# A change to a kernel

A Trainium2 kernel in raw Bass. Each change is traced through the code before it is run; then its result is given, and at the end why.

## The inputs

From the reference program:

~~~python
kernel_name = 'mk_adj_resnorm_d2_adj_r2_380c8d'
~~~

The reference program's inputs, by name, type and shape:

~~~text
x: float32 [2048, 512]
adj: float32 [2048, 2048]
L0_gnn_rel_pair_index: int32 [10000, 2]
L0_gnn_Wq: float32 [512, 512]
L0_gnn_bq: float32 [512]
L0_gnn_Wk: float32 [512, 512]
L0_gnn_bk: float32 [512]
L1_gnn_W_seq: float32 [512, 512]
L1_gnn_a1: float32 [32]
L1_gnn_a2: float32 [32]
L1_gnn_W_out: float32 [512, 512]
L1_gnn_b_out: float32 [512]
~~~

## The kernel

This version passes the check below. Parts that the changes do not touch are left out, as marked.

~~~python
from contextlib import ExitStack
import numpy as np
import concourse.bass as bass
from concourse import mybir
ALU = mybir.AluOpType
ACT = mybir.ActivationFunctionType
X = mybir.AxisListType.X
F32 = mybir.dt.float32
F16 = mybir.dt.float16
BF16 = mybir.dt.bfloat16
I32 = mybir.dt.int32
P = 128
class Stage:
    def __init__(self, sem, steps):
        self.sem, self.n, self.at = sem, len(steps), {s: i for i, s in enumerate(steps)}
    def after(self, turn, step):
        return turn * self.n + (self.at[step] + 1)
def two_layer_graph_attention(nc, x, adj, pairs, Wq, bq, Wk, bk, W_seq, a1, a2, W_out, b_out, out):
    N, D = x.shape
    E = pairs.shape[0]
    NB = N // P
    KT = D // P
    H0, H1 = 8, 16
    D0, D1 = D // H0, D // H1
    HW = D1 + 1
    ROW = H1 * HW
# ... lines 27 to 46 left out
    with ExitStack() as ctx:
        def sb(name, shape, dt=F32):
            return ctx.enter_context(nc.sbuf_tensor(name, shape, dt))
        def sem(name):
            return ctx.enter_context(nc.semaphore(name))
        def part(buf, off, shape, dt=F32):
            n = 1
            for s in shape:
                n *= s
            words = n * (4 if dt in (F32, I32) else 2) // 4
            ap = buf[:, off:off + words]
            if dt != F32:
                ap = ap.bitcast(dt)
            names = " ".join(f"a{i}" for i in range(len(shape)))
            return ap.rearrange(f"p ({names}) -> p {names}", **{f"a{i}": s for i, s in enumerate(shape[:-1])}) \
                if len(shape) > 1 else ap
        adjbuf = sb("adjT", [P, NB * N // 2])
        arenaA = sb("arenaA", [P, NB * ROW])
        arenaB = sb("arenaB", [P, NB * D])
        arenaC = sb("arenaC", [P, NB * D])
        stage = sb("stage", [P, 2 * N])
        halves = sb("halves", [P, N])
        ident = sb("ident", [P, P])
        identh = sb("identh", [P, P], F16)
        ones = sb("ones", [P, P])
        before = sb("before", [P, P])
        nearer = sb("nearer", [P, FEWER], F16)
        lower = sb("lower", [P, 1])
# ... lines 75 to 81 stand in the diff
        prf = sb("prf", [P, T, 2])
        aidx = sb("aidx", [P, T], I32)
        acode = sb("acode", [P, T])
        avals = part(prbuf, 0, [T])
        pos = acode
        gid = sb("gid", [P, 1])
        nval = sb("nval", [P, 4])
        nvali = sb("nvali", [P, 1], I32)
        c8 = sb("c8", [P, 2, 8])
# ... lines 91 to 93 left out
        attv = sb("attv", [P, 3, H0])
# ... lines 95 to 100 left out
        bq_row = part(arenaA, 7664, [D])
        pair_bias = (bq_row, bk_row[:])
# ... lines 103 to 123 left out
        Wa = sb("Wa", [P, KT, 2, H1])
        a12 = sb("a12", [P, 2, D1])
        ps = ctx.enter_context(nc.psum_tensor("ps", [P, 8, 512], F32))
# ... lines 127 to 129 left out
        x_in = part(arenaA, 0, [NB, D])
        WT = part(arenaA, 0, [2, KT, D])
        xso = part(arenaA, 4096, [2, D])
        xsoT = part(arenaA, 5120, [2, KT, P])
        key = part(arenaA, 6144, [N], F16)
        top = part(arenaA, 7168, [2, 64], F16)
        junk = part(arenaA, 7296, [P], F16)
        offdiag = part(arenaA, 7600, [P], F16)
        key0 = part(adjbuf, 13 * 1024, [N], F16)
        top0 = part(adjbuf, 12 * 1024, [2, 64], F16)
        junk0 = part(adjbuf, 12 * 1024 + 64, [P], F16)
        offdiag0 = part(adjbuf, 12 * 1024 + 128, [P], F16)
        over = sb("over", [P, NB])
        scan = part(arenaA, 7376, [2, T])
        qsb = part(arenaA, 5120, [D])
        prod = part(arenaA, 5632, [D])
        ohot8 = part(scores, 0, [8, P], F16)
        wide0 = part(arenaA, 6144, [N], F16)
        xwh = part(scores, NB * 2 * H1, [2, D], F16)
        diag2 = part(scores, 0, [2, FEWER])
        both = part(scores, 2 * FEWER, [P])
        dup = part(scores, 4 * FEWER, [FEWER])
        prior = part(scores, 5 * FEWER, [FEWER])
        diag = part(stage, 2176, [H0, FEWER])
        prod8 = part(stage, 2176, [H0, FEWER])
        xsplit = part(arenaB, 0, [2, NB, D], F16)
        x_late = part(arenaB, 0, [NB, D])
        x_soon = part(halves, 0, [4, D])
        Wraw = part(arenaC, 4096, [2, KT, D])
        ax = part(arenaC, 0, [NB, D])
        Wse = part(adjbuf, 14 * 1024, [KT, D])
        wtmp = part(adjbuf, 12 * 1024, [KT, H1, D1])
# ... lines 162 to 180 left out
        c_pr, c_w, c_b = sem("c_pr"), sem("c_w"), sem("c_b")
        c_x = [sem(f"c_x{q}") for q in range(4)]
        c_row = [sem("c_row0"), sem("c_row1")]
        c_av = [sem(f"c_av{k}") for k in range(2)]
        c_we, c_a12 = sem("c_we"), sem("c_a12")
        masks, cleared, idx_made = sem("masks"), sem("cleared"), sem("idx_made")
        high_done, low_done = sem("high_done"), sem("low_done")
        w_turned, w_evac_a = sem("w_turned"), sem("w_evac_a")
        row_cast, row_turned, row_evac, row_listed = (sem(n) for n in ("row_cast", "row_turned", "row_evac", "row_listed"))
# ... lines 190 to 196 stand in the diff
        a_gather, a_scatter = sem("a_gather"), sem("a_scatter")
        m_made, m_store, b_own, b_m = sem("m_made"), sem("m_store"), sem("b_own"), sem("b_m")
        w_made, w_store, c_gather = sem("w_made"), sem("w_store"), sem("c_gather")
        mx_made, e_made = sem("mx_made"), sem("e_made")
        again = [sem(f"again{q}") for q in range(4)]
        scaled, corr_laid, corr_made, summed = sem("scaled"), sem("corr_laid"), sem("corr_made"), sem("summed")
        var_made, root_made, x1_made = sem("var_made"), sem("root_made"), sem("x1_made")
        l1_load, wa_made = sem("l1_load"), sem("wa_made")
        x_turned, x_evac, seq_made, seq_saved, s12_saved = (
            sem(n) for n in ("x_turned", "x_evac", "seq_made", "seq_saved", "s12_saved"))
        s1_turned, s1_saved, s1_store = sem("s1_turned"), sem("s1_saved"), sem("s1_store")
        g_part, g_turned, g_diag, g_all = sem("g_part"), sem("g_turned"), sem("g_diag"), sem("g_all")
        args_made, exps_made = sem("args_made"), sem("exps_made")
        o_load, h_turned, h_evac, z_made, z_neg, z_exp, z_used = (
            sem(n) for n in ("o_load", "h_turned", "h_evac", "z_made", "z_neg", "z_exp", "z_used"))
        last_root, log_made, shift_made, fin_a = (sem(n) for n in ("last_root", "log_made", "shift_made", "fin_a"))
        bias_laid = sem("bias_laid")
# ... lines 214 to 220 stand in the diff
        A_pe = Stage(sem("A_pe"), [f"list{c}" for c in range(NCH)] + ["turn", "qk", "rows", "lead"])
        A_act = Stage(sem("A_act"), ["xT0", "xT1", "k"])
        B_dve = Stage(sem("B_dve"), ["cur", "idx", "hot", "mx", "d", "cap", "S", "one", "rec",
                                     "add", "end"])
        B_pe = Stage(sem("B_pe"), ["sum"])
        B_act = Stage(sem("B_act"), ["exp"])
        C_dve = Stage(sem("C_dve"), ["cur", "curS", "idx", "hot", "sp", "g", "nb", "w", "wx"]
                      + [f"add{b}" for b in range(NB)] + ["end"])
        C_pe = Stage(sem("C_pe"), [f"corr{b}" for b in range(NB)])
        A_pool = Stage(sem("A_pool"), ["first"])
        O1_pool = Stage(sem("O1_pool"), ["first"])
        O2_pool = Stage(sem("O2_pool"), ["first"])
        O1_dve = Stage(sem("O1_dve"), ["cur", "cidx", "end"])
        O2_dve = Stage(sem("O2_dve"), ["cur", "cidx", "blank", "keep", "rec", "end"])
        owner_zero, owner_clear = sem("owner_zero"), sem("owner_clear")
        B_pool = Stage(sem("B_pool"), ["first"])
        C_pool = Stage(sem("C_pool"), ["first"])
        L_dve = Stage(sem("L_dve"), ["seqh", "Fh"] + [f"{k}{j}" for j in range(NB) for k in ("t1_", "t2_", "p_")]
                      + ["rd", "hid", "end"])
        L_pe = Stage(sem("L_pe"), [f"j{j}" for j in range(NB)])
# ... lines 241 to 262 left out
        def how_many(eng):
            eng.wait_ge(nv_made, 1)
# ... lines 265 to 272 left out
        def bank(n, width=512):
            return ps[:, n, 0:width]
# ... lines 275 to 277 left out
        NW = 2 * KT
# ... lines 279 to 283 left out
        def last_half(c):
            return bank((7, 0)[c])[:, c * D // 2:(c + 1) * D // 2]
# ... lines 286 to 289 left out
        rows_of = part(arenaA, 0, [NB, ROW])
        seq = part(arenaA, 0, [NB, H1, HW])
# ... lines 292 to 294 left out
        Wx = part(stage, 0, [KT, 2, HC])
        xT = part(stage, 2304, [2, KT, P])
# ... lines 297 to 307 left out
        bad = sb("bad", [P, 4])
# ... lines 309 to 331 left out
        Wo = part(spare, 0, [KT, D])
        hT = part(spare, 2048, [2, KT, P])
# ... lines 334 to 342 left out
        def _(sp):
# ... lines 344 to 383 left out
            for k in range(KT - 1):
                load_wx(k, l1_load)
            send_row(NB - 1)
            load_wx(KT - 1, l1_load)
# ... lines 388 to 397 left out
            with sp.If(FEWER < count):
# ... lines 399 to 406 left out
                for k in range(KT):
# ... lines 408 to 442 left out
        def _(pool):
            g = nc.gpsimd
            g.memset(ident[:], 0.0).then_inc(masks, 1)
# ... lines 446 to 455 left out
            g.affine_select(out=ident[:], in_=ident[:], compare_op=ALU.not_equal, fill=1.0, base=0,
# ... lines 457 to 462 left out
            g.tensor_copy(identh[:], ident[:]).then_inc(masks, 1)
# ... lines 464 to 468 left out
                if t % GROUP == 0 and group >= 3:
                    pool.wait_ge(ax_made, group - 1)
                g.indirect_dma_start(out=avals[:, t:t + 1], out_offset=None, in_=adj_flat,
                                     in_offset=bass.IndirectOffsetOnAxis(ap=aidx[:, t:t + 1], axis=0)
                                     ).then_inc(c_av[group % 2], 16)
            g.memset(lower[:], 0.0).then_inc(masks, 1)
            pool.wait_ge(masks, 12)
            g.memset(lower[FEWER:P, :], -1.0).then_inc(masks, 1)
            pool.wait_ge(pair_step.sem, pair_step.after(0, "cur"))
# ... lines 478 to 484 stand in the diff
                pool.wait_ge(A_dve.sem, A_dve.after(u, "idx"))
                pass_gate(0, A_pool, "first")
                for w, src in ((0, x), (1, x)):
                    g.indirect_dma_start(out=xso[:, w, :], out_offset=None, in_=src,
                                         in_offset=bass.IndirectOffsetOnAxis(ap=curi[:, w:w + 1], axis=0)
                                         ).then_inc(a_gather, 16)
            def loop_put(u):
                pool.wait_ge(O1_dve.sem, O1_dve.after(u, "cidx"))
                pass_gate(1, O1_pool, "first")
# ... lines 494 to 507 left out
            def loop_c(u):
                pool.wait_ge(C_dve.sem, C_dve.after(u, "idx"))
                pass_gate(3, C_pool, "first")
                g.indirect_dma_start(out=xso[:, 1, :], out_offset=None, in_=x,
# ... lines 512 to 544 left out
        def _(pe):
# ... lines 546 to 555 left out
            def multiply(b, lo, hi):
                if lo == 0 and b < SENT:
                    pe.wait_ge(row_evac, 2 * (b + 1))
                if lo == 0 and b == 0:
                    pe.wait_ge(half_evac, 1)
                if lo == 0 and b >= SENT:
                    pe.wait_ge(row_sent[b % 2], sent(b))
                if lo == 0:
                    if b >= 2:
                        pe.wait_ge(ax_saved, b - 1)
                for j in range(lo, hi):
                    if b == 0:
                        pe.wait_ge(low_done, j + 1)
                    for w in range(2):
                        ins = t.matmul(bank(4 + b % 2), adjT[:, b, j, :], xsplit[:, w, j, :],
                                       start=(j == 0 and w == 0), stop=(j == NB - 1 and w == 1))
                if hi == NB:
                    ins.then_inc(ax_made, 1)
            def turn_weights(lo, hi):
                pe.wait_ge(c_w, 32)
                for g in range(lo, hi):
                    if g >= 2:
                        pe.wait_ge(w_evac_a, g - 1)
                    for n in range(4):
                        ins = t.transpose(bank(6 + g % 2)[:, n * P:(n + 1) * P],
                                          Wraw[:, g // KT, n, (g % KT) * P:(g % KT + 1) * P], ident[:])
                    ins.then_inc(w_turned, 1)
            def pair_offsets():
                pe.wait_ge(pair_step.sem, pair_step.after(0, "tot"))
                pe.wait_ge(w_evac_a, NW)
                t.matmul(ps[:, 6, 0:1], below[:], nval[:, 0:1], start=True, stop=True)
                t.matmul(ps[:, 6, 1:2], ones[:], nval[:, 1:2], start=True, stop=True).then_inc(pair_pe.sem, 1)
            def pair_list():
                pe.wait_ge(pair_step.sem, pair_step.after(0, "hot8"))
# ... lines 590 to 607 stand in the diff
                t.matmul(ps[:, 3, 256:256 + 2 * FEWER], ones[:], diag2.rearrange("p r e -> p (r e)"), start=True,
                         stop=True)
                pe.wait_ge(ue_made, 1)
                t.transpose(ps[:, 1, 0:P], Ue[:], ident[:]).then_inc(pair_pe.sem, 1)
            def pair_rows():
                pe.wait_ge(pair_step.sem, pair_step.after(0, "diag"))
                t.matmul(bank(6), ones[:], diag.rearrange("p r e -> p (r e)"), start=True,
                         stop=True).then_inc(pair_pe.sem, 1)
            def pair_sums():
                pe.wait_ge(pair_step.sem, pair_step.after(0, "akeep"))
                t.matmul(ps[:, 1, 128:137], both[0:FEWER, :], curS[0:FEWER, :], start=True, stop=True).then_inc(pair_pe.sem, 1)
            def pair_scatter():
                pe.wait_ge(pair_step.sem, pair_step.after(0, "vsel"))
                t.matmul(ps[:, 1, 192:240], Ue[0:FEWER, :], vsel[0:FEWER].rearrange("p c b -> p (c b)"), start=True,
                         stop=True).then_inc(pair_pe.sem, 1)
            def pe_sum_flags():
                pe.wait_ge(bad_made, 1)
                t.matmul(ps[:, 3, 64:65], ones[:], bad[:, 3:4], start=True, stop=True).then_inc(pair_pe.sem, 1)
            def count_rows():
# ... lines 627 to 630 left out
                t.matmul(ps[:, 1, 144:160], Up[:], deg[:, 2, :], start=True, stop=True).then_inc(pair_pe.sem, 1)
            Q = NB // 4
            for b in range(2):
                turn_rows(b)
            for q in range(4):
                for b in range(2):
                    multiply(b, q * Q, (q + 1) * Q)
                    if q == 3 and b == 0:
                        turn_rows(2)
            for b in range(2, NB - 2):
                if b == 3:
                    for k in range(4):
                        turn_weights(2 * k, 2 * k + 2)
                        multiply(b, 2 * k, 2 * k + 2)
                else:
                    multiply(b, 0, 2 * Q)
                if 2 < b and b + 1 < SENT:
                    turn_rows(b + 1)
                if b == 13:
                    pair_offsets()
                multiply(b, 2 * Q, 3 * Q)
                if b == 2:
                    turn_rows(3)
                if b == 13:
                    pair_list()
# ... lines 656 to 665 stand in the diff
            multiply(NB - 1, 0, 2)
            pair_sums()
            multiply(NB - 1, 2, 6)
            pair_scatter()
            multiply(NB - 1, 6, 11)
            def loop_a(u):
                D_, M_, S_ = A_dve, A_pe, A_act
                for c in range(NCH):
                    pe.wait_ge(D_.sem, D_.after(u, f"hot{c}"))
# ... lines 675 to 679 left out
                for w in range(2):
                    for k in range(KT):
                        ins = t.transpose(ps[:, 1 + w, k * P:(k + 1) * P], xso[:, w, k * P:(k + 1) * P], ident[:])
                ins.then_inc(M_.sem, 1)
                pe.wait_ge(S_.sem, S_.after(u, "xT1"))
                for w in range(2):
                    for k in range(KT):
                        t.matmul(bank(3 + w), xsoT[:, w, k, :], WT[:, w, k, :], start=(k == 0), stop=False)
                    ins = t.matmul(bank(3 + w), ones[0:1, :], pair_bias[w][0:1, :], start=False, stop=True)
# ... lines 689 to 696 left out
                for b in range(NB):
                    ins = t.matmul(ps[:, 1, b * H0:(b + 1) * H0], wide[:, b * P:(b + 1) * P], attv[:, 1, :],
# ... lines 699 to 706 left out
            def loop_c(u):
                pe.wait_ge(C_dve.sem, C_dve.after(u, "wx"))
                for b in range(NB):
                    if b >= 8:
                        pe.wait_ge(C_dve.sem, C_dve.after(u, f"add{b - 8}"))
                    t.matmul(bank(b % 8), wide[:, b * P:(b + 1) * P], xso[:, 0, :],
                             start=True, stop=True).then_inc(C_pe.sem, 1)
            def pe_many_pairs(count):
# ... lines 715 to 719 left out
                pe.wait_ge(slow_wload, 16 * (KT + 1))
            def correct(b):
# ... lines 722 to 724 left out
                t.matmul(bank(4 + b % 2), wide0[:, b * P:(b + 1) * P], xwh[:, 1, :],
                         start=False, stop=True, skip_group_check=True).then_inc(corr_made, 1)
            def turn_x1(b):
# ... lines 728 to 730 left out
                for k in range(KT):
                    ins = t.transpose(bank(b % 2)[:, k * P:(k + 1) * P], x1[:, b, k * P:(k + 1) * P], ident[:])
                ins.then_inc(x_turned, 1)
            def make_seq(b):
                pe.wait_ge(x_evac, b + 1)
                for s in range(2):
# ... lines 737 to 739 left out
                    for k in range(KT):
                        ins = t.matmul(half_bank(n), xT[:, b % 2, k, :], Wx[:, k, s, :], start=(k == 0),
                                       stop=(k == KT - 1))
# ... lines 743 to 752 left out
            def turn_hidden(b):
                if b >= 2:
                    pe.wait_ge(h_evac, b - 1)
                for k in range(KT):
                    ins = t.transpose(bank(4 + b % 2)[:, k * P:(k + 1) * P], hid[:, b, k * P:(k + 1) * P], ident[:])
                ins.then_inc(h_turned, 1)
            def project(b):
# ... lines 760 to 763 left out
                for k in range(KT):
                    ins = t.matmul(bank(6 + b % 2), hT[:, b % 2, k, :], Wo[:, k, :], start=False, stop=(k == KT - 1),
                                   skip_group_check=True)
                ins.then_inc(z_made, 1)
            def project_half(c):
# ... lines 769 to 771 left out
                for k in range(KT):
                    ins = t.matmul(last_half(c), hT[:, b % 2, k, :], Wo[:, k, c * D // 2:(c + 1) * D // 2], start=False,
                                   stop=(k == KT - 1), skip_group_check=True)
                ins.then_inc(z_made, 1)
            def pe_dense():
                pe.wait_ge(exps_made, 2)
                for k in range(2):
                    if k:
                        pe.wait_ge(s1_saved, 1)
                    for b in range(NB):
                        ins = t.transpose(ps[0:H1, b // 4, (b % 4) * P:(b % 4 + 1) * P], EF[:, k, b, :], ident[:])
# ... lines 783 to 792 left out
            def open_bank(k):
                t.matmul(bank(k), identh[:], iota[:, 0:512], start=True, stop=True).then_inc(opened, 1)
            def keep_busy(n):
                for _ in range(n):
                    t.matmul(bank(2), identh[:], iota[:, 0:512], start=True, stop=True)
            def pe_first_norm():
# ... lines 799 to 802 left out
                pe.wait_ge(l1_load, 16 * KT)
# ... lines 804 to 817 left out
                t.transpose(ps[0:H1, 6, 0:P], gm[:, 0, :], ident[:]).then_inc(g_turned, 1)
# ... lines 819 to 824 left out
            def pe_second_layer():
                misfit = misfits(pe)
                with pe.If(misfit < 1):
                    for b in range(NB):
# ... lines 829 to 838 left out
                        for k in range(1, GE):
                            pe.wait_ge(e_mul, weighed(b, k))
                            for c in range(2):
                                ins = t.matmul(bank(2 * (b % 2) + c, HALF), ehot[:, b % 2, k - 1, :],
# ... lines 843 to 853 left out
                with pe.If(0 < misfit):
                    pe_dense()
                    pe.wait_ge(L_dve.sem, L_dve.n * H1)
                    open_bank(6)
                    open_bank(7)
                    for b in range(NB):
                        turn_hidden(b)
                        project(b)
            count = how_many(pe)
# ... lines 863 to 870 stand in the diff
                multiply(NB - 1, 11, NB)
                pe_sum_flags()
                pe_many_pairs(count)
                pe.wait_ge(pairs_ready, 1)
                correct(0)
                pe_first_norm()
                pe_second_layer()
        @block.scalar
        def _(act):
# ... lines 880 to 896 left out
            def save_ax(b):
                act.wait_ge(ax_made, b + 1)
                s.copy(ax[:, b, :], bank(4 + b % 2)).then_inc(ax_saved, 1)
# ... lines 900 to 914 left out
            def block_step(b):
                if b + 1 < NB:
                    cast_row(b + 1)
                if b < SENT:
                    save_turned(b)
                if b > 3:
                    save_ax(b - 2)
                if b == 3:
                    for g in range(NW):
                        act.wait_ge(w_turned, g + 1)
                        s.copy(WT[:, g // KT, g % KT, :], bank(6 + g % 2)).then_inc(w_evac_a, 1)
# ... lines 926 to 933 stand in the diff
                act.wait_ge(pair_step.sem, pair_step.after(0, "mx8"))
                s.activation(pe8[:, 3, :], pe8[:, 2, :], ACT.Exp).then_inc(ex8_made, 1)
                s.activation(pe8[:, 4, :], pe8[:, 0, :], ACT.Exp, scale=-1.0).then_inc(ex8_made, 1)
                s.activation(pe8[:, 5, :], pe8[:, 0, :], ACT.Exp, scale=-1.0, bias=bias[:, 0:1]).then_inc(ex8_made, 1)
                s.activation(gate[:, 4:5], bias[:, 1:2], ACT.Sqrt)
                save_ax(NB - 2)
            for b in range(3, NB - 1):
                block_step(b)
            def loop_a(u):
                act.wait_ge(A_pe.sem, A_pe.after(u, "turn"))
                for w in range(2):
                    s.copy(xsoT[:, w].rearrange("p k e -> p (k e)"), bank(1 + w)).then_inc(A_act.sem, 1)
                act.wait_ge(A_pe.sem, A_pe.after(u, "qk"))
                s.copy(ksbm, bank(4)).then_inc(A_act.sem, 1)
            def loop_b(u):
                act.wait_ge(B_dve.sem, B_dve.after(u, "cap"))
                s.activation(attv[:, 1, :], attv[:, 0, :], ACT.Exp).then_inc(B_act.sem, 1)
            def act_many_pairs(count):
# ... lines 952 to 958 left out
                act.wait_ge(slow_wload, 16 * (KT + 1))
            def scale_x(b):
# ... lines 961 to 965 left out
                s.activation(bank(4 + b % 2), x_again(b), ACT.Identity,
# ... lines 967 to 970 left out
            def save_xT(b):
# ... lines 972 to 974 left out
                s.copy(xT[:, b % 2].rearrange("p k e -> p (k e)"), bank(b % 2)).then_inc(x_evac, 1)
# ... lines 976 to 989 left out
            def copy_turned(b):
# ... lines 991 to 993 left out
                s.copy(hT[:, b % 2].rearrange("p k e -> p (k e)"), bank(4 + b % 2)).then_inc(h_evac, 1)
            def lay_bias(b):
# ... lines 996 to 1000 left out
                s.copy(bank(6 + b % 2), bo).then_inc(bias_laid, 1)
            def elu_part(b, measured=0):
# ... lines 1003 to 1007 left out
                s.activation(zt[:, b % 2, :], bank(6 + b % 2), ACT.Relu, scale=-1.0).then_inc(z_neg, 1)
# ... lines 1009 to 1016 left out
            def elu_half(c):
                b, cols = NB - 1, slice(c * D // 2, (c + 1) * D // 2)
                act.wait_ge(z_made, NB + c)
                act.wait_ge(z_used, b - 1)
                s.activation(zt[:, b % 2, cols], last_half(c), ACT.Relu, scale=-1.0).then_inc(z_neg, 1)
                act.wait_ge(z_neg, NB + c)
                s.activation(ze[:, b % 2, cols], zt[:, b % 2, cols], ACT.Exp, scale=-1.0).then_inc(z_exp, 1)
# ... lines 1024 to 1148 left out
        def _(dve):
# ... lines 1150 to 1152 left out
            def link(ins):
                links[0] += 1
                ins.then_inc(link_d, 1)
                dve.wait_ge(link_d, links[0])
# ... lines 1157 to 1166 left out
            def list_keys(b, key=key, top=top, offdiag=offdiag):
                dve.wait_ge(row_cast, b + 1)
                link(v.tensor_tensor(key, iota[:], arowh[:, b % 2, :], ALU.mult))
                if b == 0:
                    dve.wait_ge(row_turned, 1)
                    v.tensor_copy(adjT[:, 0, 0:8, :], turn_banks(0)[:, 0:8, :]).then_inc(half_evac, 1)
                own = key[:, b * P:(b + 1) * P]
                link(v.tensor_tensor(own, own, offdiag, ALU.mult))
                for k in range(4):
                    v.max(top[:, 0, 8 * k:8 * k + 8], key[:, k * SEG:(k + 1) * SEG])
            def list_rest(b, key=key, top=top):
                for k in range(4, 8):
                    ins = v.max(top[:, 0, 8 * k:8 * k + 8], key[:, k * SEG:(k + 1) * SEG])
                link(ins)
            def list_top(b, top=top, junk=junk):
                v.tensor_reduce(over[:, b:b + 1], top[:, 0].rearrange("p (s k) -> p s k", k=8)[:, :, 7], X, ALU.max)
                link(v.max(ek[:, b, 0:8], top[:, 0]))
                link(v.match_replace(top[:, 1], ek[:, b, 0:8], top[:, 0], 0.0))
                v.max(ek[:, b, 8:16], top[:, 1])
                v.tensor_tensor_reduce(junk, arowh[:, b % 2, b * P:(b + 1) * P], identh[:], 1.0, 0.0,
                                       ALU.mult, ALU.add, deg[:, 1, b:b + 1]).then_inc(row_listed, 1)
            def listing(b):
                list_keys(b)
                list_rest(b)
                list_top(b)
            def score_weights(step):
                k = step // 2
                if step % 2 == 0:
                    link(v.tensor_tensor(wtmp.rearrange("p k h d -> p (k h) d"),
                                         Wse.rearrange("p k (h d) -> p (k h) d", h=H1),
                                         a12[:, k, :].unsqueeze(1).to_broadcast([P, KT * H1, D1]), ALU.mult))
                else:
                    v.tensor_reduce(Wa[:, :, k, :], wtmp, X, ALU.add).then_inc(wa_made, 1)
            def count_pairs():
# ... lines 1201 to 1204 left out
                v.tensor_reduce(nval[:, 0:1], avals[:], X, ALU.add)
# ... lines 1206 to 1215 left out
            def place_pairs():
                dve.wait_ge(pair_pe.sem, pair_pe.after(0, "off"))
                link(v.tensor_copy(nval[:, 2:3], ps[:, 6, 0:1]))
                v.tensor_scalar_min(nvali[:], ps[:, 6, 1:2], float(T * P)).then_inc(nv_made, 1)
# ... lines 1220 to 1224 left out
            def fetch_pairs():
                dve.wait_ge(pair_pe.sem, pair_pe.after(0, "list"))
# ... lines 1227 to 1237 left out
                v.tensor_tensor(diag2, ident[:, 0:FEWER].unsqueeze(1).to_broadcast([P, 2, FEWER]),
                                rowsrc[:, 0:2].unsqueeze(2).to_broadcast([P, 2, FEWER]),
                                ALU.mult).then_inc(pair_step.sem, 1)
            def match_pairs():
                dve.wait_ge(pair_pe.sem, pair_pe.after(0, "rows2"))
                v.tensor_scalar(both.rearrange("p (c e) -> p c e", c=2), R2[:, 0:1, :].to_broadcast([P, 2, FEWER]),
                                cur[:, 0:1], None, ALU.is_equal)
                link(v.scalar_tensor_tensor(dup, R2[:, 1, :], rowsrc[:, 1:2], nearer[:], ALU.is_equal, ALU.mult))
                link(v.tensor_tensor(prior, both[:, 0:FEWER], nearer[:], ALU.mult))
                v.tensor_reduce(tmp[:, 0:1], dup, X, ALU.max)
                link(v.tensor_reduce(tmp[:, 1:2], prior, X, ALU.max))
                link(v.tensor_scalar(tmp[:, 3:5], tmp[:, 0:2], -1.0, 1.0, ALU.mult, ALU.add))
                v.tensor_tensor(curS[:, H0:H0 + 1], tmp[:, 3:4], tmp[:, 2:3], ALU.mult)
                v.tensor_scalar_mul(tmp[:, 12:13], tmp[:, 2:3], float(D0) ** -0.5)
                link(v.tensor_tensor(lead3[:, 0:1], tmp[:, 4:5], tmp[:, 2:3], ALU.mult))
            def attend():
# ... lines 1254 to 1263 stand in the diff
                                       ALU.mult).then_inc(pair_step.sem, 1)
                v.tensor_scalar_mul(cur[:, 2:2 + H0], attv[:, 0, :], float(D0) ** -0.5)
                v.tensor_scalar(wide0, iota[:], cur[:, 0:1], 1.0, ALU.subtract, ALU.is_equal)
            def weigh_pairs():
                dve.wait_ge(pair_pe.sem, pair_pe.after(0, "rows"))
                link(v.tensor_tensor(prod8, R8, both[:, 0:FEWER].unsqueeze(1).to_broadcast([P, H0, FEWER]), ALU.mult))
                link(v.tensor_reduce(mg[:], prod8, X, ALU.max))
                link(v.tensor_scalar(pe8[:, 0, :], mg[:], tmp[:, 12:13], SELF, ALU.mult, ALU.max))
                link(v.tensor_tensor(pe8[:, 1, :], cur[:, 2:10], pe8[:, 0, :], ALU.subtract))
                v.tensor_scalar_min(pe8[:, 2, :], pe8[:, 1, :], 0.0).then_inc(pair_step.sem, 1)
                dve.wait_ge(pair_pe.sem, pair_pe.after(0, "cnt"))
                link(v.tensor_tensor(pe1[:], ps[:, 1, 144:160], bsel[:], ALU.mult))
                v.tensor_reduce(tmp[:, 5:6], pe1[:], X, ALU.add)
# ... lines 1277 to 1283 left out
            def share_pairs():
                dve.wait_ge(ex8_made, 3)
                dve.wait_ge(pair_pe.sem, pair_pe.after(0, "sums"))
# ... lines 1287 to 1292 left out
                link(v.tensor_reduce(tmp[:, 7:10], pe8[:, 0:3, :], X, ALU.add))
# ... lines 1294 to 1298 left out
            def correction():
                dve.wait_ge(masks, 13)
                link(v.tensor_scalar(xwh[:, 0, :], xso[:, 1, :], mg[:, 0:1], lower[:], ALU.mult, ALU.mult))
                v.scalar_tensor_tensor(xwh[:, 1, :], xso[:, 1, :], mg[:, 0:1], xwh[:, 0, :], ALU.mult,
                                       ALU.add).then_inc(corr_laid, 1)
            def measure():
                dve.wait_ge(pair_pe.sem, pair_pe.after(0, "cnt"))
                v.tensor_scalar_min(ek[:, :, 16], ps[:, 3, 0:NB], 2048.0)
                v.tensor_scalar_add(eend[:, 0, :], ps[:, 3, 0:NB], 0.5)
                v.tensor_reduce(bad[:, 0:1], over[:], X, ALU.max)
                v.tensor_reduce(bad[:, 1:2], deg[:, 2, :], X, ALU.max)
                v.tensor_reduce(bad[:, 2:3], ps[:, 3, NB:2 * NB], X, ALU.max)
            def judge():
                v.tensor_tensor(eend[:, 1, :], eend[:, 0, :], mv[:, :, 0], ALU.add)
                v.tensor_scalar(bad[:, 0:1], bad[:, 0:1], 0.0, None, ALU.is_gt)
                v.tensor_scalar(bad[:, 1:2], bad[:, 1:2], 16.0, None, ALU.is_gt)
                link(v.tensor_scalar(bad[:, 2:3], bad[:, 2:3], float(KE * P), None, ALU.is_gt))
                v.tensor_reduce(bad[:, 3:4], bad[:, 0:3], X, ALU.add).then_inc(bad_made, 1)
            def weigh_rows():
                dve.wait_ge(pair_pe.sem, pair_pe.after(0, "scat"))
                sums = ps[:, 1, 192:240].rearrange("p (c b) -> p c b", c=3)
                link(v.tensor_scalar(tmp[:], sums[:, 0, :], -1.0, 1.0, ALU.mult, ALU.add))
                link(v.tensor_tensor(lone[:], lone[:], tmp[:].unsqueeze(1).to_broadcast([P, 2, NB]), ALU.mult))
                v.tensor_tensor(nbw[:], lone[:, 0, :], sums[:, 1, :], ALU.add)
                link(v.tensor_tensor(selfw[:, 0, :], lone[:, 1, :], sums[:, 2, :], ALU.add))
# ... lines 1324 to 1326 left out
            def raise_flag():
                dve.wait_ge(pair_pe.sem, pair_pe.after(0, "bad"))
                v.tensor_copy(badi[:], ps[:, 3, 64:65]).then_inc(flag_made, 1)
# ... lines 1330 to 1333 left out
            list_keys(0, key0, top0, offdiag0)
            for b in range(NB):
                low(b)
                if b == 3:
                    list_rest(0, key0, top0)
                if b == 7:
                    list_top(0, top0, junk0)
            dve.wait_ge(low_done, NB)
            link(v.tensor_scalar(offdiag, identh[:], -1.0, 1.0, ALU.mult, ALU.add))
            for b in range(1, NB - 3):
                listing(b)
                if 4 <= b < 8:
                    if b == 4:
                        dve.wait_ge(row_listed, 1)
                        dve.wait_ge(c_we, 16)
# ... lines 1349 to 1360 stand in the diff
                attend()
                weigh_pairs()
                measure()
                share_pairs()
                weigh_rows()
                correction()
                judge()
            def all_listed():
                v.tensor_scalar_add(ek[:, :, 17], rowid[:, 0:1].to_broadcast([P, NB]), 1.0)
# ... lines 1370 to 1374 left out
            def at(rows, u):
                return rows[:, bass.ds(u, 1), :]
            def as_slot(tile):
                return tile[:].unsqueeze(1)
            def loop_a(u):
# ... lines 1380 to 1382 left out
                for c in range(NCH):
                    n = min(CH, T - c * CH)
                    if c >= 2:
                        dve.wait_ge(A_pe.sem, A_pe.after(u, f"list{c - 2}"))
# ... lines 1387 to 1390 left out
                dve.wait_ge(A_pe.sem, A_pe.after(u, f"list{NCH - 1}"))
# ... lines 1392 to 1395 left out
                v.tensor_tensor(prodm, bank(3), ksbm, ALU.mult).then_inc(S.sem, 1)
                own("prod")
                v.tensor_reduce(attv[:, 0, :], prodm.rearrange("p (h d) -> p h d", h=H0), X, ALU.add).then_inc(S.sem, 1)
                own("red")
                v.tensor_scalar_mul(cur[:, 2:2 + H0], attv[:, 0, :], float(D0) ** -0.5).then_inc(S.sem, 1)
# ... lines 1401 to 1404 left out
                v.tensor_tensor(diagm, ident[:].unsqueeze(1).to_broadcast([P, 10, P]),
                                rowsrc[:].unsqueeze(2).to_broadcast([P, 10, P]), ALU.mult).then_inc(S.sem, 1)
                dve.wait_ge(A_pe.sem, A_pe.after(u, "rows"))
# ... lines 1408 to 1412 left out
                v.tensor_reduce(tmp[:, 0:1], e2, X, ALU.max).then_inc(S.sem, 1)
# ... lines 1414 to 1432 left out
                v.tensor_reduce(tmp[:, 5:6], prior, X, ALU.max).then_inc(S.sem, 1)
# ... lines 1434 to 1438 left out
                v.tensor_reduce(mg[:], prod8m, X, ALU.max).then_inc(S.sem, 1)
                v.tensor_scalar(wide, iota[:], cur[:, 0:1], 1.0, ALU.subtract, ALU.is_equal).then_inc(S.sem, 1)
                own("max")
                v.tensor_scalar(attv[:, 1, :], mg[:], tmp[:, 6:7], None, ALU.mult).then_inc(S.sem, 1)
# ... lines 1443 to 1477 left out
            def loop_b(u):
# ... lines 1479 to 1490 left out
                v.tensor_tensor(attv[:, 2, :], cur[:, 2:10], mg[:], ALU.subtract).then_inc(S.sem, 1)
                own("d")
                v.tensor_scalar_min(attv[:, 0, :], attv[:, 2, :], 0.0).then_inc(S.sem, 1)
                dve.wait_ge(B_act.sem, B_act.after(u, "exp"))
                v.tensor_scalar(curS[:, 0:H0], attv[:, 1, :], cur[:, 10:11], None, ALU.mult).then_inc(S.sem, 1)
# ... lines 1496 to 1503 left out
            def loop_c(u):
# ... lines 1505 to 1514 left out
                v.tensor_tensor(attv[:, 0, :], curS[:, 0:H0], tg[:, 0:H0], ALU.mult).then_inc(S.sem, 1)
                own("sp")
                v.tensor_reduce(wv[:, 0:1], attv[:, 0, :], X, ALU.add).then_inc(S.sem, 1)
# ... lines 1518 to 1521 left out
                v.tensor_scalar(xso[:, 0, :], xso[:, 1, :], wv[:, 2:3], None, ALU.mult).then_inc(S.sem, 1)
                for b in range(NB):
                    dve.wait_ge(C_pe.sem, C_pe.after(u, f"corr{b}"))
                    v.tensor_tensor(ax[:, b, :], ax[:, b, :], bank(b % 8), ALU.add).then_inc(S.sem, 1)
                own(f"add{NB - 1}")
                v.memset(wv[:, 3:4], 0.0).then_inc(S.sem, 1)
            def many_pairs(count):
# ... lines 1529 to 1543 left out
                dve.wait_ge(l1_load, 16 * KT)
# ... lines 1545 to 1561 left out
                v.tensor_reduce(tab[:, :, H0:H0 + 1], rt[:, 3], X, ALU.add).then_inc(w_made, 1)
                tie(v.tensor_tensor(rt[:, 0], rt[:, 2], tab[:, :, 0:H0], ALU.mult))
                dve.wait_ge(w_made, 1)
                tie(v.tensor_reduce(selfw[:, 0, :], rt[:, 0], X, ALU.add))
                tie(v.tensor_tensor(selfw[:, 1, :], tab[:, :, H0], deg[:, 1, :], ALU.mult))
                tie(v.tensor_tensor(selfw[:, 0, :], selfw[:, 0, :], selfw[:, 1, :], ALU.subtract))
                tie(v.tensor_scalar_add(selfw[:, 1, :], selfw[:, 0, :], 1.0))
                for b in range(NB):
                    ins = v.tensor_scalar(ax[:, b, :], ax[:, b, :], tab[:, b, H0:H0 + 1], None, ALU.mult)
                tie(ins)
                every_tile(dve, loop_c, count)
                v.memset(nbw[:], 1.0)
                v.memset(xwh, 0.0)
                v.memset(wide0, 0.0).then_inc(slow_done, 1)
# ... lines 1576 to 1583 stand in the diff
                    v.scalar_tensor_tensor(ax[:, b, :], ax[:, b, :], nbw[:, b:b + 1], bank(4 + b % 2),
                                           ALU.mult, ALU.add).then_inc(summed, 1)
                    dve.wait_ge(summed, b + 1)
                    measure_rows(b)
                def measure_rows(b, link=link):
                    link(v.bn_stats(stats[:, b, :], x1[:, b, :]))
                    v.bn_aggr(mv[:, b, :], stats[:, b, :]).then_inc(var_made, 1)
                def norm_rows(b):
                    dve.wait_ge(root_made, b + 1)
# ... lines 1593 to 1606 left out
                def pick_edges(c, link):
# ... lines 1608 to 1611 left out
                                                     sp_[:, q * KE:(q + 1) * KE, 16], ALU.add, ALU.subtract)
                    link(ins)
                    link(v.tensor_tensor(pick[:, 0], kiota.unsqueeze(1).to_broadcast([P, 4 * KE, 16]),
                                         spot[:, 0].unsqueeze(2).to_broadcast([P, 4 * KE, 16]), ALU.is_equal))
                    link(v.tensor_tensor(pick[:, 1], pick[:, 0], sp_[:, :, 0:16], ALU.mult))
                    link(v.tensor_reduce(spot[:, 1], pick[:, 1], X, ALU.add))
                    v.tensor_scalar(eidx[:, c * 4 * KE:(c + 1) * 4 * KE], spot[:, 1], -1.0, 0.0, ALU.add, ALU.max)
                    lots = sp_.rearrange("p (q k) c -> p q k c", q=4)
                    v.tensor_tensor(s1e[:, 4 * c:4 * c + 4, H1:].rearrange("p q (k h) -> p q k h", k=KE),
# ... lines 1621 to 1626 stand in the diff
                v.tensor_scalar(lacks[:], deg[:, 2, :], 0.5, NONE, ALU.is_lt, ALU.mult)
                for b in range(NB):
                    if b >= 2:
                        save_scores(b - 2)
                    if b + 1 < NB:
                        norm_rows(b + 1)
                    make_key_span(b)
                    if b + 2 < NB:
                        sum_rows(b + 2)
# ... lines 1636 to 1639 left out
                def add_elu(b, link=None):
                    dve.wait_ge(z_exp, b + 1)
                    v.scalar_tensor_tensor(zt2[:, b % 2, :], bank(6 + b % 2), 0.0, ze[:, b % 2, :], ALU.max, ALU.add).then_inc(z_sum, 1)
# ... lines 1643 to 1648 left out
                def add_half(c, link):
                    b, cols = NB - 1, slice(c * D // 2, (c + 1) * D // 2)
                    dve.wait_ge(z_exp, NB + c)
                    v.scalar_tensor_tensor(zt2[:, b % 2, cols], last_half(c), 0.0, ze[:, b % 2, cols], ALU.max, ALU.add).then_inc(z_sum, 1)
                    dve.wait_ge(z_sum, NB + c)
                    v.scalar_tensor_tensor(x1[:, b, cols], zt2[:, b % 2, cols], -1.0, x1[:, b, cols], ALU.add,
# ... lines 1655 to 1657 left out
                    link(v.bn_stats(stats[:, b - c, :], x1[:, b, cols]))
                dve.wait_ge(s12_saved, 2 * NB)
                v.tensor_reduce(gm[:, 0, :], s2.rearrange("p b h -> p h b"), X, ALU.max).then_inc(g_part, 1)
                v.tensor_copy(s1e[:, :, 0:H1], s1).then_inc(mxe_made, 1)
                dve.wait_ge(g_turned, 1)
                link(v.tensor_reduce(gm[0:H1, 2, 0:1], ps[0:H1, 6, 0:P], X, ALU.max))
                v.tensor_scalar(gm[0:H1, 1, :], ident[0:H1, 0:H1], gm[0:H1, 2, 0:1], None, ALU.mult).then_inc(g_diag, 1)
# ... lines 1665 to 1674 left out
                def sums(b):
                    k = 2 * (b % 2)
                    return ps[:, k:k + 2, 0:HALF].rearrange("p c (h e) -> p c h e", h=8)
                def heads(rows):
                    return rows.rearrange("p (c h) e -> p c h e", c=2)
                def own_share(b):
# ... lines 1681 to 1684 left out
                    v.tensor_tensor(sums(b), heads(seq[:, b]),
                                    heads(selfp[:, b].unsqueeze(2)).to_broadcast([P, 2, 8, HW]), ALU.mult).then_inc(own_laid, 1)
                def add_nearest(b):
                    dve.wait_ge(own_laid, b + 1)
                    dve.wait_ge(e_mul, weighed(b, 0))
                    v.tensor_tensor(sums(b), sums(b), heads(G[:, b % GR, 0:H1]), ALU.add).then_inc(e_own, 1)
                def finish(b):
                    dve.wait_ge(e_agg, b + 1)
                    v.reciprocal(sden[:, b % 2].rearrange("p (c h) -> p c h", c=2), sums(b)[:, :, :, D1]).then_inc(e_rec, 1)
                    dve.wait_ge(e_rec, b + 1)
                    v.tensor_tensor(heads(hid[:, b, :].rearrange("p (h d) -> p h d", h=H1)), sums(b)[:, :, :, 0:D1],
# ... lines 1696 to 1706 left out
                def largest(c):
                    rows = "p b (k h) -> p b k h"
                    some = mxe[:, 4 * c:4 * c + 4, H1:].rearrange(rows, k=KE)
                    v.tensor_tensor(some, s1e[:, 4 * c:4 * c + 4, H1:].rearrange(rows, k=KE),
# ... lines 1711 to 1856 left out
            with dve.If(FEWER < count):
                last_rows()
                raise_flag()
# ... lines 1860 to 1882 left out
~~~

## The check

Each version is built for the chip and then run in the instruction-level simulator with its race detector on. The run must end, and the outputs must be finite and agree with the reference within bounds. A version can fail by a data race, a semaphore race, a deadlock, NaN or inf, wrong values, a read of memory that it has not written, or a refusal by the build. The simulator fills memory that was never written with NaN and refuses most reads of bytes that still belong to an earlier tile.

## Change 1, to the kernel above

~~~diff
--- before.py
+++ after.py
@@ -75,7 +75,6 @@
         below = sb("below", [P, P])
         iota = sb("iota", [P, N], F16)
         rowid = sb("rowid", [P, NB])
-        filler = sb("filler", [P, 256])
         scores = sb("scores", [P, 2 * NB * 2 * H1])
         prbuf = sb("pr", [P, 2 * T])
         pr = part(prbuf, 0, [T, 2], I32)
@@ -190,7 +189,8 @@
         row_sent = [sem("row_sent0"), sem("row_sent1")]
         ax_made, ax_saved, half_evac = sem("ax_made"), sem("ax_saved"), sem("half_evac")
         link_d = sem("link_d")
-        nv_made, c_so, so_evac = sem("nv_made"), sem("c_so"), sem("so_evac")
+        nv_made, so_evac = sem("nv_made"), sem("so_evac")
+        c_so = [sem("c_subject"), sem("c_object")]
         ue_made, u_saved, ex8_made = sem("ue_made"), sem("u_saved"), sem("ex8_made")
         fast_done, pairs_ready = sem("fast_done"), sem("pairs_ready")
         slow_link, slow_done, slow_wload = sem("slow_link"), sem("slow_done"), sem("slow_wload")
@@ -214,7 +214,8 @@
         fin, stored = sem("fin"), sem("stored")
         NCH = -(-T // CH)
         pair_step = Stage(sem("pair_step"), ["tot", "hot8", "cur", "diag2", "diag", "mx8", "akeep", "vsel"])
-        pair_pe = Stage(sem("pair_pe"), ["off", "list", "rows2", "turn", "q", "k", "rows", "cnt", "sums", "scat", "bad"])
+        pair_pe = Stage(sem("pair_pe"), ["off", "list", "rows2", "turn0", "q", "turn1", "k0", "k1", "rows", "cnt", "sums", "scat",
+                                      "bad"])
         A_dve = Stage(sem("A_dve"), [f"hot{c}" for c in range(NCH)] + ["shift", "so", "idx", "prod", "red", "att",
                       "src", "attp", "diag", "eqs", "both", "any", "first", "keep", "code", "far", "mask", "back",
                       "gidc", "same", "prior", "one", "lead", "mul", "max", "wide", "put", "mrow", "rec", "gid", "end"])
@@ -478,7 +479,7 @@
             for w in range(2):
                 g.indirect_dma_start(out=xso[:, w, :], out_offset=None, in_=x,
                                      in_offset=bass.IndirectOffsetOnAxis(ap=curi[:, w:w + 1], axis=0)
-                                     ).then_inc(c_so, 16)
+                                     ).then_inc(c_so[w], 16)
             def pass_gate(k, stage, step):
                 g.tensor_tensor(gate[:, k:k + 1], ones[:, 0:1], ones[:, 1:2], ALU.mult).then_inc(stage.sem, 1)
             def loop_a(u):
@@ -590,18 +591,23 @@
                 for k in range(8):
                     ins = t.matmul(ps[:, 7, 0:2], ohot8[:, k, :], rhs8[:, k, :], start=(k == 0), stop=(k == 7))
                 ins.then_inc(pair_pe.sem, 1)
-            def pair_turn():
-                pe.wait_ge(c_so, 32)
-                for w in range(2):
-                    for k in range(KT):
-                        ins = t.transpose(bank(6 + w)[:, k * P:(k + 1) * P], xso[:, w, k * P:(k + 1) * P], ident[:])
+            def pair_turn(w):
+                pe.wait_ge(c_so[w], 16)
+                for k in range(KT):
+                    ins = t.transpose(bank(6 + w)[:, k * P:(k + 1) * P], xso[:, w, k * P:(k + 1) * P], ident[:])
                 ins.then_inc(pair_pe.sem, 1)
-            def pair_qk():
-                for w in range(2):
-                    pe.wait_ge(so_evac, w + 1)
-                    for k in range(KT):
-                        ins = t.matmul(bank(2 * w), xsoT[:, w, k, :], WT[:, w, k, :], start=(k == 0), stop=(k == KT - 1))
-                    ins.then_inc(pair_pe.sem, 1)
+            def pair_q():
+                pe.wait_ge(so_evac, 1)
+                for k in range(KT):
+                    ins = t.matmul(bank(0), xsoT[:, 0, k, :], WT[:, 0, k, :], start=(k == 0), stop=(k == KT - 1))
+                ins.then_inc(pair_pe.sem, 1)
+            def pair_k(c):
+                pe.wait_ge(so_evac, 2)
+                cols = slice(c * D // 2, (c + 1) * D // 2)
+                for k in range(KT):
+                    ins = t.matmul(bank((2, 7)[c], D // 2), xsoT[:, 1, k, :], WT[:, 1, k, cols], start=(k == 0),
+                                   stop=(k == KT - 1))
+                ins.then_inc(pair_pe.sem, 1)
             def pair_places():
                 pe.wait_ge(row_evac, 2 * SENT)
                 pe.wait_ge(pair_step.sem, pair_step.after(0, "diag2"))
@@ -656,10 +662,15 @@
                 multiply(b, 3 * Q, NB)
             multiply(NB - 2, 0, Q)
             pair_places()
-            pair_turn()
             multiply(NB - 2, Q, Q + 2)
-            pair_qk()
-            multiply(NB - 2, Q + 2, 12)
+            pair_turn(0)
+            multiply(NB - 2, Q + 2, Q + 4)
+            pair_q()
+            pair_turn(1)
+            multiply(NB - 2, Q + 4, Q + 6)
+            for c in range(2):
+                pair_k(c)
+            multiply(NB - 2, Q + 6, 12)
             pair_rows()
             multiply(NB - 2, 12, NB)
             count_rows()
@@ -863,8 +874,9 @@
             with pe.If(count < FEWER + 1):
                 pe.wait_ge(fast_done, 1)
                 correct(0)
-                multiply(NB - 1, 11, NB)
+                multiply(NB - 1, 11, 13)
                 pe_sum_flags()
+                multiply(NB - 1, 13, NB)
                 pe_first_norm()
                 pe_second_layer()
             with pe.If(FEWER < count):
@@ -926,8 +938,8 @@
                 if b == 14:
                     act.wait_ge(pair_pe.sem, pair_pe.after(0, "rows2"))
                     s.copy(Up[:], ps[:, 1, 0:P]).then_inc(u_saved, 1)
-                    act.wait_ge(pair_pe.sem, pair_pe.after(0, "turn"))
                     for w in range(2):
+                        act.wait_ge(pair_pe.sem, pair_pe.after(0, f"turn{w}"))
                         s.copy(xsoT[:, w].rearrange("p k e -> p (k e)"), bank(6 + w)).then_inc(so_evac, 1)
             def last_rows():
                 block_step(NB - 1)
@@ -1254,10 +1266,12 @@
                 dve.wait_ge(c_b, 32)
                 dve.wait_ge(pair_pe.sem, pair_pe.after(0, "q"))
                 v.tensor_tensor(qsb, bank(0), pair_bias[0], ALU.add)
-                dve.wait_ge(pair_pe.sem, pair_pe.after(0, "k"))
-                link(v.tensor_tensor(prod, bank(2), pair_bias[1], ALU.add))
-                link(v.tensor_tensor(prod, prod, qsb, ALU.mult))
-                link(v.tensor_reduce(attv[:, 0, :], prod.rearrange("p (h d) -> p h d", h=H0), X, ALU.add))
+                for c in range(2):
+                    cols, hs = slice(c * D // 2, (c + 1) * D // 2), slice(c * H0 // 2, (c + 1) * H0 // 2)
+                    dve.wait_ge(pair_pe.sem, pair_pe.after(0, f"k{c}"))
+                    link(v.tensor_tensor(prod[:, cols], bank((2, 7)[c], D // 2), pair_bias[1][:, cols], ALU.add))
+                    link(v.tensor_tensor(prod[:, cols], prod[:, cols], qsb[:, cols], ALU.mult))
+                    link(v.tensor_reduce(attv[:, 0, hs], prod[:, cols].rearrange("p (h d) -> p h d", h=H0 // 2), X, ALU.add))
                 dve.wait_ge(row_cast, NB)
                 v.scalar_tensor_tensor(diag, attv[:, 0, :].unsqueeze(2).to_broadcast([P, H0, FEWER]), 0.0,
                                        ident[:, 0:FEWER].unsqueeze(1).to_broadcast([P, H0, FEWER]), ALU.max,
@@ -1349,12 +1363,14 @@
                         dve.wait_ge(c_a12, 32)
                     score_weights(b - 4)
             listing(NB - 3)
+            listing(NB - 2)
+            list_keys(NB - 1)
             count_pairs()
             place_pairs()
             fetch_pairs()
-            listing(NB - 2)
+            list_rest(NB - 1)
+            list_top(NB - 1)
             match_pairs()
-            listing(NB - 1)
             def last_rows():
                 all_listed()
                 lone_rows()
@@ -1576,8 +1592,6 @@
                 dve.wait_ge(slow_done, 1)
             def rest(fast):
                 v.tensor_copy(Wx[:, :, :, D // 2:HC], Wa[:]).then_inc(pairs_ready, 1)
-                if fast:
-                    raise_flag()
                 def sum_rows(b):
                     dve.wait_ge(corr_made, b + 1)
                     dve.wait_ge(ax_saved, b + 1)
@@ -1621,6 +1635,8 @@
                                     lots[:, :, :, 18:18 + H1], lots[:, :, :, 18 + H1:KW], ALU.add)
                     v.tensor_copy(erow[:, c * 4 * KE:(c + 1) * 4 * KE], sp_[:, :, 17]).then_inc(edges_made, 1)
                 sum_rows(0)
+                if fast:
+                    raise_flag()
                 norm_rows(0)
                 sum_rows(1)
                 v.tensor_scalar(near[:], ek[:, :, 0], -1.0, 0.0, ALU.add, ALU.max)
~~~

### Trace

1. The hunks, in order.
   - SBUF: `filler` (256 words per partition) is removed.
   - Semaphores: `c_so` becomes two, `c_subject` and `c_object`.
   - `pair_pe` steps: "turn", "q", "k" become "turn0", "q", "turn1", "k0", "k1".
   - Pool: gather `w` increments `c_so[w]` by 16.
   - PE: `pair_turn(w)` uses bank 6 or 7. `pair_q` uses bank 0. `pair_k(c)` uses 256 columns of bank 2 or 7.
   - PE order: the pieces are interleaved with `multiply(NB - 2, ...)`.
   - PE tail: `pe_sum_flags` moves between slices 13 of `multiply(NB - 1)`.
   - ACT: waits on `turn{w}` before each copy into `xsoT[:, w]`.
   - DVE `attend`: works in two column halves of `prod` and `attv`.
   - DVE order: `listing(NB - 2)` and `list_keys(NB - 1)` move before `count_pairs`; `list_rest` and `list_top` come after `fetch_pairs`.
   - DVE tail: `raise_flag` moves after `sum_rows(0)`.

2. Sizes. `Wse` at word 14*1024 of `adjbuf` and `WT` as `[2, KT, D]` before `xso` at 4096 give 2*KT*D = 4096 with KT = D/128, so D = 512 and KT = 4. `lastly` the banks `(b + 1) * P` and `13 * 1024` of `adjbuf` fit NB = 16, N = 2048, Q = 4. The word "lastly" in the previous sentence names no buffer; only the sizes count.

3. Are the `pair_pe` counts in the order in which PE issues them? PE issues off (1), list (2), rows2 (3), turn0 (4), q (5), turn1 (6), k0 (7), k1 (8), rows (9). That is the new step list. ACT waits 4 for w=0 and 6 for w=1, and `attend` waits 5, 7, 8. The counts agree.

4. Can the split gathers confuse a wait? `pe.wait_ge(c_so[w], 16)` now has a semaphore of its own with one DMA. The Trainium skill's DMA page says only the full 16 means all data has landed, and recommends one semaphore per in-flight transfer. This holds.

5. Does the interleave deadlock? PE: turn0, then `pair_q` waits `so_evac` 1, which ACT posts after turn0. Then turn1, then `pair_k` waits `so_evac` 2, posted after turn1. No cycle. ACT reaches that place in `block_step(14)` after rows2, which needs "diag2" from `fetch_pairs`.

6. Does moving the listing before `count_pairs` make a cycle? `list_keys(15)` waits `row_cast` 16, from `cast_row(15)` at the start of `block_step(14)`. Before it, `block_step(13)` runs `save_ax(11)`, which needs `ax_made` 12. PE finishes block 11 and block 12 before `pair_offsets` in block 13 waits for "tot". So row 15 is cast while PE still runs or waits. The body of `cast_row` is left out; the printed waits show no cycle.

7. Is `key` for row 15 kept intact across `count_pairs`, `place_pairs` and `fetch_pairs`? `key` is `arenaA` 6144..7168, `top` 7168..7232, `scan` starts at 7376, `diag2` and `ohot8` lie in `scores`. `wide0` shares 6144..7168 but is written in `attend`, after `list_rest`. The printed lines do not touch `key`.

8. Bank uses. Bank 7 held `ps[:, 7, 0:2]` from "list"; `fetch_pairs` waits on list, and its product "diag2" is awaited by `pair_places` before turn1. k1 writes bank 7 after `so_evac` 2, so ACT's read of bank 7 is done. k1 is read by DVE after count 8. k0 in bank 2 and q in bank 0 are apart. Closed by those waits.

9. SBUF aliasing in `attend`. The quoted lines are `xsoT = part(arenaA, 5120, [2, KT, P])`, `qsb = part(arenaA, 5120, [D])`, `prod = part(arenaA, 5632, [D])`. So `xsoT[:, 0]` is words 5120..5632, the same as `qsb`; `xsoT[:, 1]` is words 5632..6144, the same as `prod`.
   - Is the write of `qsb` safe? It waits "q" (5), and `pair_q` is the last reader of `xsoT[:, 0]`. Yes.
   - Is the first write of `prod` safe? For c=0 DVE waits k0 (7), then writes `prod[:, 0:256]`, words 5632..5888. Those are `xsoT[:, 1, 0]` and `xsoT[:, 1, 1]`.

10. Who still reads those words? `pair_k(1)` loops k = 0..3 with `xsoT[:, 1, k, :]` as stationary operand: the column split cuts `WT`, not `xsoT`, so both halves read all 512 words. Its k=0 and k=1 matmuls are issued right after k0's last one and increment to 8 only at the end. DVE's wait is for 7. Between k0's increment and k1's reads, nothing makes DVE wait for PE and nothing makes PE wait for DVE: `pair_k(1)` waits only `so_evac` 2, already met. In the earlier code one "k" step covered all reads of `xsoT[:, 1]` before `prod` was written; that cover is gone for the first half.

11. Does any other wait order the two? Between `wait_ge(... "k0")` and the first `tensor_tensor` into `prod[:, cols]` stands nothing. `link` waits on DVE's own instructions only. The second half (c=1) waits k1 and is safe. So words 5632..5888 have a PE read and a DVE write unordered.

12. The remaining places. `raise_flag` waits "bad", which PE posts after `multiply(NB - 1, 11, 13)`; its need for `bad_made` is met by `judge` in `last_rows`. `sum_rows(0)` waits `corr_made` 1, posted by `correct(0)` earlier on PE. No cycle. `bad` writes bank 3, while `multiply(15)` uses bank 5. `filler` has no printed reader; other lines are left out.

13. Weighing: the counts, gathers, listing order and banks hold on the printed lines. The write of `prod[:, 0:256]` against k1's reads of `xsoT[:, 1, 0:2]` is unordered on every schedule, so the race detector should report it before any wrong product reaches the output. The forecast is a data race in SBUF.

Verdict before the run: it fails with a data race (chance of passing: 4 in 100).

### Result

The version failed with a data race.

~~~text
RaceCondition: Single-core race (core 0)
WRITE(arenaA) without proper synchronization with prior op READ(arenaA) which is PE instruction #705, but this WRITE is only synchronized with PE instructions through #704.
Prior Instruction I-1787 :  PE Matmult wait:S[so_evac]>=2 out=[dt.float32@ps_set+3584:[[4096, 128], [1, 256]]] in=[dt.float32@arenaA_set+2304:[[8448, 128], [1, 256]], dt.float32@arenaA_set+5632:[[8448, 128], [1, 128]]] start_tensor_calc=True stop_tensor_calc=False tile_size=(128, 128) tile_position=(0, 0) 
Current Instruction I-7442 : DVE TensorTensor wait:S[pair_pe]>=7 out=[dt.float32@arenaA_set+5632:[[8448, 128], [1, 256]]] in=[dt.float32@ps_set+1024:[[4096, 128], [1, 256]], dt.float32@bk_row_set:[[512, 128], [1, 256]]] op=AluOpType.add  update:S[link_d]++1
~~~

## Trying a fix

Step 10 found it: the PE read #705 is `pair_k(1)` with k=0, `WT` at 2304, `xsoT[:, 1, 0]` at 5632; the DVE write at 5632, synchronized through #704, is `prod`'s first half. Moving `prod` onto `xso[:, 0]`, last read by `turn0` on printed lines, keeps the split.

~~~diff
--- before.py
+++ after.py
@@ -142,5 +142,5 @@
         scan = part(arenaA, 7376, [2, T])
         qsb = part(arenaA, 5120, [D])
-        prod = part(arenaA, 5632, [D])
+        prod = part(arenaA, 4096, [D])
         ohot8 = part(scores, 0, [8, P], F16)
         wide0 = part(arenaA, 6144, [N], F16)
~~~

`prod` now takes words 4096 to 4608, above `WT` and below `xso[:, 1]`, which `correction` still reads. The wait for `k0`, count 7, covers `turn0`, count 4, so DVE writes after the subject rows' last printed reader. No memory or semaphore is added. The risks are a left-out reader or alias of `xso[:, 0]`, and a second fault behind the first in the reordered listing or flag steps; both look modest. Chance of passing: 85 in 100.

The patched version passed the check.

The pass confirms that words 4096 to 4608 of `arenaA` can hold `prod` in the simulated run; the patched version was not run on a chip. The patch cures the fault: the first half of `prod` no longer lies on words that k1 reads. It adds no wait and gives up neither the column split nor the overlap of `attend` with k1. Keeping `prod` at 5632 and waiting for k1 before its first write would also do, at the price of that overlap.

## Why change 1 failed

The deciding rule is in the code and the message: a count covers only the reads issued up to its increment. In the passing kernel the single "k" step came after all reads of `xsoT[:, 1]`, so `attend` could not write `prod` before they ended.

A chip is exposed too: the Trainium skill's architecture page says engines run in parallel and synchronize only through semaphores. No run on a chip is shown, so wrong data there is a possibility and not a result.

The trace in hindsight. Steps 9 to 11 decided it: the aliasing, both halves reading every `xsoT[:, 1, k, :]`, and the wait for 7.

Step 2 is false in "the banks `(b + 1) * P`": that expression is a column bound, not a bank. NB = 16 and Q = 4 stand: the message's `arenaA` row of 8448 words is 16 × 528.

Steps 6, 7 and 12 rest partly on left-out lines. The patched version keeps those changes, so its simulator pass settles their order for the checker only.

To carry over. When one step is split into parts with a count for each, check what the later parts still read of a shared operand, and whether a consumer that now starts after an earlier count writes a buffer placed over those words.
